# A change to a kernel

A Trainium2 kernel in raw Bass for eight cores. Each change is traced through the code before it is run; then its result is given, and at the end why.

## The inputs

From the reference program:

~~~python
kernel_name = 'mk_seq_preln_d1_jaxref_1024_b41d9e'
def setup_inputs(seed: int = 0):
    np.random.seed(seed)
    _w = jnp.asarray
    def _L0_attn_setup():
        import jax, jax.numpy as jnp
        import numpy as np
        BLOCK = 1024
        def _block_cumsum_flat(x):
            shape = x.shape
            flat = x.reshape(-1, BLOCK)
            y = jnp.cumsum(flat, axis=-1)
            return y.reshape(shape)
        key = jax.random.key(seed)
        k1, k2, k3 = jax.random.split(key, 3)
        b, s, h = (8, 4096, 1024)
        x = jax.random.normal(k1, (b, s, h), dtype=jnp.float32)
        bound = 1.0 / np.sqrt(h)
        W = jax.random.uniform(k2, (h, h), dtype=jnp.float32, minval=-bound, maxval=bound)
        bias = jax.random.uniform(k3, (h,), dtype=jnp.float32, minval=-bound, maxval=bound)
        return {'x': x, 'W': W, 'bias': bias}
    _L0_attn_in = _L0_attn_setup()
    def _L0_ffn_setup():
        import jax, jax.numpy as jnp
        import numpy as np
        D_IN, D_HID = (1024, 4096)
        def _ternary(key, shape):
            return jax.random.randint(key, shape, -1, 2).astype(jnp.float32)
        def _tlin(x, w, s):
            return jnp.einsum('bsi,oi->bso', x, w) * s
        key = jax.random.key(seed)
        ks = jax.random.split(key, 12)
        inv = lambda fan: 1.0 / np.sqrt(fan).astype(np.float32)
        return {'x': jax.random.normal(ks[0], (4, 2048, D_IN), dtype=jnp.float32), 'w1_w': _ternary(ks[1], (D_HID, D_IN)), 'w1_s': jax.random.uniform(ks[2], (D_HID,), dtype=jnp.float32) * inv(D_IN), 'w2_w': _ternary(ks[3], (D_HID, D_IN)), 'w2_s': jax.random.uniform(ks[4], (D_HID,), dtype=jnp.float32) * inv(D_IN), 'h1_w': _ternary(ks[5], (D_HID, D_HID)), 'h1_s': jax.random.uniform(ks[6], (D_HID,), dtype=jnp.float32) * inv(D_HID), 'h2_w': _ternary(ks[7], (D_HID, D_HID)), 'h2_s': jax.random.uniform(ks[8], (D_HID,), dtype=jnp.float32) * inv(D_HID), 'w3_w': _ternary(ks[9], (D_IN, D_HID)), 'w3_s': jax.random.uniform(ks[10], (D_IN,), dtype=jnp.float32) * inv(D_HID)}
    _L0_ffn_in = _L0_ffn_setup()
    _d = {
        "L0_attn_x": _L0_attn_in["x"],
        "L0_attn_W": _L0_attn_in["W"],
        "L0_attn_bias": _L0_attn_in["bias"],
        "L0_ffn_w1_w": _L0_ffn_in["w1_w"],
        "L0_ffn_w1_s": _L0_ffn_in["w1_s"],
        "L0_ffn_w2_w": _L0_ffn_in["w2_w"],
        "L0_ffn_w2_s": _L0_ffn_in["w2_s"],
        "L0_ffn_h1_w": _L0_ffn_in["h1_w"],
        "L0_ffn_h1_s": _L0_ffn_in["h1_s"],
        "L0_ffn_h2_w": _L0_ffn_in["h2_w"],
        "L0_ffn_h2_s": _L0_ffn_in["h2_s"],
        "L0_ffn_w3_w": _L0_ffn_in["w3_w"],
        "L0_ffn_w3_s": _L0_ffn_in["w3_s"],
    }
    _x0 = _d["L0_attn_x"]
    _d["L0_attn_x"] = jax.random.normal(jax.random.fold_in(jax.random.key(seed), 1), (8, 2048, 1024), dtype=_x0.dtype)
    del _x0
    return _d
~~~

## The kernel

This version passes the check below. Parts that the changes do not touch are left out, as marked.

~~~python
import numpy as np
import ml_dtypes
import concourse.bass as bass
import concourse.mybir as mybir
from contextlib import ExitStack
from concourse.bass_utils import run_bass_kernel_spmd
BF16NP = ml_dtypes.bfloat16
F32 = mybir.dt.float32
BF16 = mybir.dt.bfloat16
AF = mybir.ActivationFunctionType
ALU = mybir.AluOpType
ADD, SUB, MUL = ALU.add, ALU.subtract, ALU.mult
P = 128
C = 1024
HT = 512
NCH = 2
TPC = NCH * C
# ... lines 18 to 24 left out
SECOND_BANK = (5, 4)
NU = 52
NQ = 44
def first(n):
    return n % NU in (16, 32, 48)
def order_of(n):
    return ORDER_FIRST if first(n) else ORDER
def opener(n, p):
    return (OPENS_FIRST if first(n) else OPENS)[p]
def layer_of(i):
    return "w12" if i < 16 else "h1" if i < 32 else "h2" if i < 48 else "w3"
def group_of(n):
    c, i = divmod(n, NU)
    return NQ * c + (i // 2 if i < 16 else i - 8)
def last_unit(q):
    c, g = divmod(q, NQ)
    return NU * c + (2 * g + 1 if g < 8 else g + 8)
def doubled(n):
    c, i = divmod(n, NU)
    return (NU + 16) * c + (2 * (i + 1) if i < 16 else 16 + i + 1)
def pairs_upto(n):
    c, i = divmod(n, NU)
    return 16 * c + min(i + 1, 16)
def hidden_upto(n):
    c, i = divmod(n, NU)
    return 32 * c + max(0, min(i + 1, 48) - 16)
def outs_upto(n):
    c, i = divmod(n, NU)
    return 4 * c + max(0, i + 1 - 48)
def plain_upto(n):
    return n + 1 - outs_upto(n)
PLACES = {}
for _c, _first in ((0, dict(B11=1, B21=8, B22=3, B12=2, T1=2, T3=0, T2=5, T4=6, X=4, XT=7)),
                   (1, dict(B11=1, B21=2, B22=3, B12=8, T1=8, T3=4, T2=7, T4=6, X=5, XT=0))):
    PLACES[_c, "h1"] = dict(_first, free=(_first["X"], _first["XT"]))
    for _l, _n in (("h1", "h2"), ("h2", "w3")):
        _o = PLACES[_c, _l]
        PLACES[_c, _n] = dict(B11=_o["free"][0], B21=_o["free"][1], B12=_o["B11"], T1=_o["B11"], B22=_o["T2"],
                              T3=_o["T1"], T2=_o["B21"], T4=_o["T3"], free=(_o["B22"], _o["T4"]))
# ... lines 64 to 76 left out
NEXT = {"w12": "h1", "h1": "h2", "h2": "w3"}
RHS = {1: "B11", 2: "B21", 3: "B22", 4: "T4", 5: "T1", 6: "T2", 7: "T3"}
def tensor_order():
# ... lines 80 to 84 left out
    for n in range(NCH * NU):
        out += [("P", n, p) for p in order_of(n)]
# ... lines 87 to 89 left out
PE_AT = {k: i + 1 for i, k in enumerate(tensor_order())}
CHAINS = [k for k in tensor_order() if k[0] not in ("P", "H") or (k[0] == "H" and k[1:] not in ((0, 0), (0, 1), (0, 2)))
          or (k[0] == "P" and opener(k[1], k[2]) == k[2])]
CHAIN_AT = {k: i for i, k in enumerate(CHAINS)}
for _o in range(3):
    CHAIN_AT["H", 0, _o] = CHAIN_AT["H0", _o]
def build_nc():
    nc = bass.Bass("TRN2", target_bir_lowering=False)
    def din(name, shape, dt=F32):
        return nc.dram_tensor(name, shape, dt, kind="ExternalInput").ap()
# ... lines 100 to 111 left out
    ones_d = din("ones", [P, P], BF16)
    outT = nc.dram_tensor("outT", [1024, TPC], F32, kind="ExternalOutput").ap()
    x1d = nc.dram_tensor("x1d", [1024, TPC], F32, kind="Internal").ap()
    xnd = nc.dram_tensor("xnd", [P, 8192], BF16, kind="Internal").ap()
    sp12 = nc.dram_tensor("sp12", [P, 8192], BF16, kind="Internal").ap()
    sp22 = nc.dram_tensor("sp22", [P, 8192], BF16, kind="Internal").ap()
    with ExitStack() as stack:
        ec = stack.enter_context
        def sb(name, n, dt):
            return ec(nc.sbuf_tensor(name, [P, n], dt))
        def sem(name):
            return ec(nc.semaphore(name))
        sl = [sb("sl%d" % i, 8192, BF16) for i in range(9)]
# ... lines 125 to 130 stand in the diff
        sh1_sb = sb("sh1_sb", 32, F32)
        sh2_sb = sb("sh2_sb", 32, F32)
        s3_sb = sb("s3_sb", 8, F32)
        bias_sb = sb("bias_sb", 8, F32)
        cst = sb("cst", 3, F32)
        ps = [ec(nc.psum_tensor("ps%d" % i, [P, C], F32)) for i in range(4)]
        s_const, s_brow = sem("s_const"), sem("s_brow")
        s_wl = [sem("s_wl%d" % i) for i in range(ND)]
        s_x0l = [[sem("s_x0l%d_%d" % (h, i)) for i in range(ND)] for h in range(2)]
        s_x1l = [sem("s_x1l%d" % i) for i in range(ND)]
        s_x1 = [sem("s_x1_%d" % c) for c in range(NCH)]
        s_xnst, s_xnld = sem("s_xnst"), sem("s_xnld")
        s_w = [[sem("s_w%d_%d" % (i, b)) for b in range(4)] for i in range(2)]
        s_st12 = [sem("s_st12_%d" % i) for i in range(2)]
# ... lines 145 to 151 stand in the diff
        v_xbf, v_var, v_xc, v_xn = sem("v_xbf"), sem("v_var"), sem("v_xc"), sem("v_xn")
        v_t, v_x1 = sem("v_t"), sem("v_x1")
        v_S = {k: sem("v_S%d" % k) for k in (1, 2, 3, 4)}
        v_T = {k: sem("v_T%d" % k) for k in (1, 2, 3, 4)}
        v_X = {k: sem("v_X%d" % k) for k in (1, 2, 3, 4)}
        v_uD = sem("v_uD")
        v_u2, v_q, v_c22, v_c12, v_c21 = sem("v_u2"), sem("v_q"), sem("v_c22"), sem("v_c12"), sem("v_c21")
        v_r12, v_r21, v_r22 = sem("v_r12"), sem("v_r21"), sem("v_r22")
        e_c11 = sem("e_c11")
        a_sq, a_cast, a_mbf, a_msq = sem("a_sq"), sem("a_cast"), sem("a_mbf"), sem("a_msq")
        a_ln, a_exp = sem("a_ln"), sem("a_exp")
        a_s1, a_s1s = sem("a_s1"), sem("a_s1s")
        a_c22, a_c12, a_c21 = sem("a_c22"), sem("a_c12"), sem("a_c21")
        g_u0, g_u1 = sem("g_u0"), sem("g_u1")
        block = ec(nc.Block())
        def f32(t, lo, n):
            return t[:, lo // 2: lo // 2 + 2 * n].bitcast(F32)
        def x_t(c, i):
            return f32(sl[2 * c + i // 4], 4096 * (i % 4), C)
        def w_raw(i):
            return f32(sl[4 + i // 4], 4096 * (i % 4), C)
        def w_cum(i):
            return sl[6][:, i * C:(i + 1) * C]
        def xbf(c, i):
            return sl[7 + c][:, i * C:(i + 1) * C]
        def xb2(c, i):
            return sl[4 + c][:, i * C:(i + 1) * C]
        def sq(k, c, i):
            t = {(1, 0): raw[1], (1, 1): raw[0], (2, 0): raw[1], (2, 1): sl[0]}[k, c]
            return t[:, i * C:(i + 1) * C]
        def half(ap, h):
            return ap[:, h * HT:(h + 1) * HT]
        def msq(k, c, h):
            return f32(sl[8], 8192 + 2048 * h, HT) if (k, c) == (2, 1) else tmp[:, 2048 + 512 * h: 2560 + 512 * h]
        def var(k, c, h):
            if (k, c) == (2, 1):
                return f32(sl[8], 12288 + 2048 * h, HT)
            lo = C * (k == 1 and c == 1) + HT * h
            return tmp[:, lo:lo + HT]
        def root1(c):
            return tmp[:, C * c: C * c + C]
        mbf = tmp[:, 3072:3584].bitcast(BF16)
        rbf = (tmp[:, 3584:4096].bitcast(BF16), sl[7][:, 7168:8192])
        ones_row = sums[:, 0:C]
# ... lines 196 to 201 left out
        def lhs(q, p):
            if p in (1, 2, 4, 7):
                return blk(q, {1: 0, 2: 1, 7: 2, 4: 3}[p])
            return ssum({5: 1, 6: 2, 3: 4}[p])
        def x_blk(c, i, h, k0=0, k1=4):
            t = sl[PLACES[c, "h1"]["X"]]
            return t[:, (4 * i + k0) * C: (4 * i + k1) * C].rearrange("p (k t) -> p k t", t=C)[:, :, h * HT:(h + 1) * HT]
        def x_sum(c, k):
            t = sl[PLACES[c, "h1"]["XT"]]
            j = {2: 0, 3: 1, 4: 2}[k]
            return t[:, j * 2048:(j + 1) * 2048]
        def x_sum3(c, k):
            return x_sum(c, k).rearrange("p (k t) -> p k t", t=HT)
        def rhs_first(c, p, k):
            if p in (1, 2, 3, 5):
                i, h = {1: (0, 0), 2: (1, 0), 3: (1, 1), 5: (0, 1)}[p]
                return sl[PLACES[c, "h1"]["X"]][:, (4 * i + k) * C + h * HT: (4 * i + k) * C + (h + 1) * HT]
            return x_sum(c, {6: 2, 7: 3, 4: 4}[p])[:, k * HT:(k + 1) * HT]
        def opnd(c, layer, name, k0, k1=None):
            t = sl[PLACES[c, layer][name]]
            return t[:, k0 * HT:(k0 + 1 if k1 is None else k1) * HT]
        def big(c, j):
            return f32(sl[PLACES[c, "h1"]["T4"]], 4096 * j, C)
        def s1_big(c):
            return big(c, 0)
        def s1s_big(c):
            return big(c, 1)
        def u2_big(c):
            return big(c, 2)
        def q_big(c):
            return big(c, 3)
        c21_big, c22_big = tmp[:, 0:1024], tmp[:, 1024:2048]
        gate0 = tmp[:, 2048:2560].bitcast(BF16)
        gate1 = tmp[:, 2560:3072].bitcast(BF16)
        def stage12(k):
            return tmp[:, 256 * (k % 2): 256 * (k % 2) + 256].bitcast(BF16)
# ... lines 238 to 245 stand in the diff
            return bank(("P", n, opener(n, p)))
        def one_bank(n, p):
            return half(bank_of(n, p), 1 if first(n) and p in SECOND_BANK else 0)
        def read_out(key):
            if key[0] == "BIAS":
                return v_bias, 1
            if key[0] == "LN":
                return v_var, ln_no(*key[1:])
            if key[0] == "H0":
                return v_x1, key[1] + 1
            if key[0] == "H":
                return v_x1, 8 * key[1] + key[2] + 1
            n, p = key[1], key[2]
# ... lines 259 to 262 left out
            if p == 3:
                return v_c22, doubled(n)
# ... lines 265 to 274 left out
        def _(e):
# ... lines 276 to 278 left out
            for h in range(2):
                for i in range(ND):
                    e.dma_start(out=half(x_t(0, i), h), in_=xT[i * P:(i + 1) * P, h * HT:(h + 1) * HT]
                                ).then_inc(s_x0l[h][i], 16)
            for i in range(ND):
                e.dma_start(out=x_t(1, i), in_=xT[i * P:(i + 1) * P, C:2 * C]).then_inc(s_x1l[i], 16)
            for c in range(NCH):
                for i in range(ND):
                    e.wait_ge(v_x1, ND * c + i + 1)
                    e.dma_start(out=x1d[i * P:(i + 1) * P, c * C:(c + 1) * C], in_=x_t(c, i)).then_inc(s_x1[c], 16)
            e.wait_ge(v_xn, 16)
            e.dma_start(out=xnd, in_=sl[5][:, :]).then_inc(s_xnst, 16)
            def spill(n, k):
                c, i = divmod(n, NU)
                j = (i - 16) % 16
                m = hidden_upto(n)
                if j < 15:
                    e.wait_ge(a_c22, m)
                    e.dma_start(out=sp22[:, j * HT:(j + 1) * HT], in_=stage22(k)).then_inc(s_st22[k % 2], 16)
                    e.wait_ge(a_c12, m + 2 * pairs_upto(n))
                    e.dma_start(out=sp12[:, j * HT:(j + 1) * HT], in_=stage12(k)).then_inc(s_st12[k % 2], 16)
                    return
                nxt = NEXT[layer_of(i)]
                done = 15 * (m // 16)
                for t in range(2):
                    e.wait_ge(s_st12[t], 16 * ((done + 1 - t) // 2))
                e.wait_ge(s_pe, PE_AT["P", n, 1])
                for t, (k0, k1) in enumerate(SPILL_PARTS):
                    e.dma_start(out=opnd(c, nxt, "B12", k0, k1), in_=sp12[:, k0 * HT:k1 * HT]).then_inc(s_b12[t], 16)
                for t in range(2):
                    e.wait_ge(s_st22[t], 16 * ((done + 1 - t) // 2))
                e.wait_ge(s_pe, PE_AT["P", n, 6])
                for t, (k0, k1) in enumerate(SPILL_PARTS):
                    e.dma_start(out=opnd(c, nxt, "B22", k0, k1), in_=sp22[:, k0 * HT:k1 * HT]).then_inc(s_b22[t], 16)
            k = 0
            for c in range(NCH):
                for i in range(16, 48):
                    n = NU * c + i
                    spill(n, k)
                    k += i % 16 < 15
                    if i == 31:
                        for t in range(2):
                            e.wait_ge(s_b12[t], 16 * (2 * c + 1))
                            e.wait_ge(s_b22[t], 16 * (2 * c + 1))
                    if i == 47 and c == 0:
# ... lines 324 to 349 stand in the diff
                        e.wait_ge(ready, cnt)
                        e.dma_start(out=outT[o * P:(o + 1) * P, c * C + h * HT: c * C + (h + 1) * HT], in_=t
                                    ).then_inc(s_out[b], 16)
            for b in range(4):
                e.wait_ge(s_out[b], 16 * 8)
        @block.gpsimd
        def _(e):
            def load(q, b):
                c, g = divmod(q, NQ)
                src, r = (w12, g) if g < 8 else (h1w, g - 8) if g < 24 else (h2w, g - 24) if g < 40 else (w3w, g - 40)
                r = 4 * r + b
                e.dma_start(out=blk(q, b), in_=src[r * P:(r + 1) * P, :]).then_inc(s_w[q % 2][b], 16)
# ... lines 362 to 378 left out
            for c in range(NCH):
                for p in range(16):
                    n = NU * c + p
                    if n == 0:
                        e.wait_ge(s_x1[0], 128)
                        e.wait_ge(s_x1[1], 128)
                    e.wait_ge(v_c22, doubled(n))
                    e.wait_ge(a_c12, hidden_upto(n) + 2 * pairs_upto(n))
                    for h, name in enumerate(("B12", "B22")):
                        e.tensor_tensor(opnd(c, "h1", name, p), half(gate1, h), half(c22_big, h), MUL).then_inc(g_u1, 1)
                    e.wait_ge(v_c21, doubled(n))
                    for h, name in enumerate(("B11", "B21")):
                        e.tensor_tensor(opnd(c, "h1", name, p), half(gate0, h), half(c21_big, h), MUL).then_inc(g_u0, 1)
                    if p % 2 == 1:
                        refill(NQ * c + p // 2)
                for i in range(16, NU):
                    refill(group_of(NU * c + i))
        @block.tensor
        def _(e):
# ... lines 398 to 437 left out
                m.then_inc(s_pe, 1)
            def weights_ready(n, p):
                q = group_of(n)
                if p in (1, 2, 4):
                    e.wait_ge(s_w[q % 2][{1: 0, 2: 1, 4: 3}[p]], 16 * (q // 2 + 1))
                else:
                    e.wait_ge(v_S[{5: 1, 6: 2, 7: 3, 3: 4}[p]], q + 1)
            def chain_ready(n, p):
                if p == opener(n, p):
                    wait_banks(("P", n, p))
                elif first(n) and p in SECOND_BANK:
                    pass
# ... lines 450 to 456 stand in the diff
                    e.wait_ge(v_q, doubled(n))
                else:
                    e.wait_ge(v_c22, doubled(n))
            def first_layer(c, pr):
                n = NU * c + pr
                q = group_of(n)
                for p in ORDER:
                    weights_ready(n, p)
                    chain_ready(n, p)
                    if pr == 0 and p in (1, 2, 3):
                        if c == 0:
                            e.wait_ge(v_xn, ND)
                        else:
                            e.wait_ge(s_xnld, 16)
                    elif pr == 0:
                        e.wait_ge(v_X[{5: 1, 6: 2, 7: 3, 4: 4}[p]], c + 1)
                    for h in range(2):
                        for k in range(4):
                            j = ((2 * (pr % 2) + h) * 4 + k) * P
                            m = e.matmul(half(bank_of(n, p), h), lhs(q, p)[:, j:j + P], rhs_first(c, p, k),
                                         start=(p == opener(n, p) and k == 0), stop=(k == 3), skip_group_check=True)
                    m.then_inc(s_pe, 1)
            def operand_ready(n, p, k):
                c, i = divmod(n, NU)
                l = (i - 16) // 16
                if p == 4:
                    if k in (0, 8):
                        e.wait_ge(v_T[4], T_NO[4, c, l, k + 8])
                elif l == 0:
                    if k in (0, 15):
                        if p in (1, 2, 3):
                            e.wait_ge(g_u1 if p == 3 else g_u0, 2 * (16 * c + max(k + 1, 15)))
                        else:
                            t = {5: 1, 6: 2, 7: 3}[p]
                            e.wait_ge(v_T[t], T_NO[t, c, 0, max(k + 1, 15)])
                elif p == 1:
                    if k == 0:
                        e.wait_ge(e_c11, doubled(n - 1))
                elif p == 2:
                    if k in (0, 15):
                        e.wait_ge(a_c21, 32 * c + 16 * l - (k == 0))
                elif p == 3:
                    if k in (0, 8):
                        e.wait_ge(s_b22[k // 8], 16 * (2 * c + l))
                    if k == 15:
                        e.wait_ge(a_c22, 32 * c + 16 * l)
                elif p == 6:
                    if k in (0, 8):
                        e.wait_ge(v_T[2], T_NO[2, c, l, k + 8])
# ... lines 506 to 525 stand in the diff
                if o == 2:
                    norm(1, 0, 1)
                wait_banks(("H0", o))
                attn_half(0, o, 0)
            for o in range(3):
                attn_half(0, o, 1)
            for o in range(3, 6):
                attn(0, o)
            norm(1, 1, 0)
            norm(1, 1, 1)
            attn(0, 6)
            attn(0, 7)
            attn(1, 0)
# ... lines 539 to 543 left out
            for c in range(NCH):
# ... lines 545 to 549 left out
                for i in range(16, NU):
                    unit(NU * c + i)
        @block.vector
        def _(e):
            def variance(k, c, h):
                e.wait_ge(a_msq, ln_no(k, c, h))
                e.scalar_tensor_tensor(var(k, c, h), half(bank(("LN", k, c, h)), 1), INV_D, msq(k, c, h), MUL, SUB
# ... lines 557 to 574 left out
            def residual(c, o):
# ... lines 576 to 581 left out
                e.tensor_tensor(h[:, :], h[:, :], root1(c), MUL).then_inc(v_t, 1)
                e.wait_ge(v_t, ND * c + o + 1)
                e.scalar_tensor_tensor(x_t(c, o), h[:, :], bias_sb[:, o:o + 1], x_t(c, o), ADD, ADD).then_inc(v_x1, 1)
            def weight_sum(q, k):
# ... lines 586 to 593 left out
                elif k == 2:
# ... lines 595 to 599 left out
                elif k == 3:
# ... lines 601 to 609 left out
            def x_sums(c):
                if c == 0:
                    e.wait_ge(v_xn, 8)
                else:
                    e.wait_ge(s_xnld, 16)
# ... lines 615 to 620 left out
            def t3(c, layer, k0, k1):
                e.tensor_tensor(opnd(c, layer, "T3", k0, k1), opnd(c, layer, "B22", k0, k1),
                                opnd(c, layer, "B12", k0, k1), SUB).then_inc(v_T[3], 1)
            def t2(c, layer, k0, k1, no):
                e.wait_ge(v_T[3], no)
                e.tensor_tensor(opnd(c, layer, "T2", k0, k1), opnd(c, layer, "T3", k0, k1),
                                opnd(c, layer, "B11", k0, k1), ADD).then_inc(v_T[2], 1)
            def t1(c, layer, k0, k1):
                e.tensor_tensor(opnd(c, layer, "T1", k0, k1), opnd(c, layer, "B12", k0, k1),
                                opnd(c, layer, "B11", k0, k1), SUB).then_inc(v_T[1], 1)
            def t4(c, l):
                layer = ("h1", "h2", "w3")[l]
                for k0, k1 in ((0, 8), (8, 16)):
                    e.tensor_tensor(opnd(c, layer, "T4", k0, k1), opnd(c, layer, "B21", k0, k1),
                                    opnd(c, layer, "T2", k0, k1), SUB).then_inc(v_T[4], 1)
            def scale2(pr, h):
                return s2_sb[:, 2 * pr + h: 2 * pr + h + 1]
            def first_layer(c, pr):
                n = NU * c + pr
                A, B, D = bank_of(n, 1), bank_of(n, 6), bank_of(n, 5)
                e.wait_ge(s_pe, PE_AT["P", n, 6])
                e.wait_ge(a_s1, plain_upto(n))
                if n:
                    e.wait_ge(a_c12, hidden_upto(n - 1) + 2 * pairs_upto(n - 1))
                e.tensor_tensor(u2_big(c), B[:, :], s1_big(c), ADD).then_inc(v_u2, 1)
# ... lines 646 to 652 stand in the diff
                if pr % 2 == 0:
                    weight_sum(group_of(n), 4)
                else:
                    weight_sum(group_of(n) + 1, 1)
                    weight_sum(group_of(n) + 1, 2)
                e.wait_ge(s_pe, PE_AT["P", n, 7])
                e.wait_ge(v_q, doubled(n))
                if n:
                    e.wait_ge(g_u1, 2 * pairs_upto(n - 1))
                if pr == 0 and c:
                    for b in range(4):
                        e.wait_ge(s_out[b], 64)
                for h in range(2):
                    e.scalar_tensor_tensor(half(c22_big, h), half(B, h), scale2(pr, h), half(q_big(c), h),
                                           MUL, ADD).then_inc(v_c22, 1)
                e.wait_ge(s_pe, PE_AT["P", n, 3])
                e.wait_ge(v_u2, n + 1)
                e.tensor_tensor(u2_big(c), D[:, :], u2_big(c), ADD).then_inc(v_c12, 1)
                e.wait_ge(s_pe, PE_AT["P", n, 4])
                if n:
                    e.wait_ge(g_u0, 2 * pairs_upto(n - 1))
                for h in range(2):
                    e.scalar_tensor_tensor(half(c21_big, h), half(B, h), scale2(pr, h), half(s1s_big(c), h),
                                           MUL, ADD).then_inc(v_c21, 1)
                if pr == 15:
                    weight_sum(group_of(n) + 1, 4)
                    weight_sum(group_of(n) + 1, 3)
# ... lines 680 to 683 left out
            def hidden_sums(c, k0, k1):
                e.wait_ge(g_u1, 2 * (16 * c + k1))
                e.wait_ge(g_u0, 2 * (16 * c + k1))
                if k0 == 0 and c == 0:
                    e.wait_ge(s_xnst, 16)
                    e.wait_ge(s_pe, PE_AT["LN", 2, 1, 1])
                t3(c, "h1", k0, k1)
                t2(c, "h1", k0, k1, T_NO[3, c, 0, k1])
                t1(c, "h1", k0, k1)
            def hidden(n):
                c, i = divmod(n, NU)
                B, D = one_bank(n, 6), one_bank(n, 5)
                q = group_of(n)
                nxt, l = NEXT[layer_of(i)], i // 16
                m = hidden_upto(n)
# ... lines 699 to 701 left out
                e.wait_ge(a_c12, m - 1 + 2 * pairs_upto(n))
                e.tensor_tensor(u2_h, B, s1_h, ADD).then_inc(v_u2, 1)
# ... lines 704 to 706 left out
                e.wait_ge(a_c22, m - 1)
                e.tensor_tensor(q_h, D, s1_h, ADD).then_inc(v_q, 1)
# ... lines 709 to 713 left out
                e.wait_ge(v_q, doubled(n))
                e.tensor_tensor(q_h, B, q_h, ADD).then_inc(v_c22, 1)
# ... lines 716 to 720 left out
                e.wait_ge(v_u2, n + 1)
                e.tensor_tensor(u2_h, D, u2_h, ADD).then_inc(v_c12, 1)
# ... lines 723 to 728 left out
                e.tensor_tensor(s1_h, B, s1_h, ADD).then_inc(v_c21, 1)
                if last:
                    e.wait_ge(a_c22, m)
                    e.wait_ge(a_c12, m + 2 * pairs_upto(n))
                    t3(c, nxt, 15, 16)
                    e.wait_ge(e_c11, doubled(n))
                    t2(c, nxt, 0, 8, T_NO[3, c, l, 8])
                    t2(c, nxt, 8, 16, T_NO[3, c, l, 16])
                    t1(c, nxt, 0, 16)
            def hidden_first(n):
                c, i = divmod(n, NU)
                B, B2, D, D2 = (one_bank(n, p) for p in (6, 4, 3, 5))
                q = group_of(n)
                l = (i - 16) // 16
                m = hidden_upto(n)
                e.wait_ge(s_pe, PE_AT["P", n, 6])
                e.wait_ge(a_s1, plain_upto(n))
                e.wait_ge(a_c12, m - 1 + 2 * pairs_upto(n))
                e.tensor_tensor(u2_h, B, s1_h, ADD).then_inc(v_u2, 1)
                e.wait_ge(v_u2, n + 1)
                e.tensor_tensor(u2_h, D, u2_h, ADD).then_inc(v_uD, 1)
# ... lines 750 to 759 left out
                e.tensor_tensor(s1_h, B, s1_h, ADD).then_inc(v_q, 1)
                e.wait_ge(v_q, doubled(n))
                if i == 16:
                    e.wait_ge(g_u1, 2 * pairs_upto(n))
                if m > 1:
                    e.wait_ge(a_c22, m - 1)
                e.tensor_tensor(q_h, D2, s1_h, ADD).then_inc(v_c22, 1)
                weight_sum(q + 1, 1)
                weight_sum(q + 1, 2)
                e.wait_ge(s_pe, PE_AT["P", n, 4])
                e.wait_ge(v_c22, doubled(n))
                e.tensor_tensor(s1_h, B2, s1_h, ADD).then_inc(v_c21, 1)
            def outputs(n):
# ... lines 773 to 804 stand in the diff
                e.wait_ge(s_pe, PE_AT["P", n, 3])
                e.wait_ge(v_r12, outs_upto(n))
                e.scalar_tensor_tensor(x12, D, sa, x12, MUL, ADD).then_inc(v_c12, 1)
                e.wait_ge(s_pe, PE_AT["P", n, 4])
                e.wait_ge(v_r21, outs_upto(n))
                e.scalar_tensor_tensor(x21, B, sb_, x21, MUL, ADD).then_inc(v_c21, 1)
                if c == 0 and j == 1:
                    x_sums(1)
# ... lines 813 to 847 stand in the diff
                e.wait_ge(v_r21, outs_upto(n))
                e.scalar_tensor_tensor(x21, B2, sb_, x21, MUL, ADD).then_inc(v_c21, 1)
            e.memset(cst[:, 0:1], EPS)
            e.memset(cst[:, 1:2], -0.5)
            e.memset(cst[:, 2:3], 1.0)
            e.memset(ones_row, 1.0).then_inc(v_set, 1)
            e.wait_ge(v_set, 1)
            e.wait_ge(s_brow, 16)
            e.tensor_tensor_scan(bsum, ones_row[0:1, :], brow, 0.0, MUL, ADD).then_inc(v_bsum, 1)
            for i in range(ND):
                e.wait_ge(s_wl[i], 16)
                e.tensor_tensor_scan(w_cum(i), ones_row, w_raw(i), 0.0, MUL, ADD).then_inc(v_wcum, 1)
            for i in range(ND):
# ... lines 861 to 907 left out
            for c in range(NCH):
# ... lines 909 to 918 left out
                for i in range(16, NU):
                    n = NU * c + i
                    if i in (16, 32):
                        hidden_first(n)
                    elif i < 48:
                        hidden(n)
                    elif i == 48:
# ... lines 926 to 929 left out
        def _(e):
            for dst, src in ((ones_sb, ones_d), (s1_sb, s1c), (s2_sb, s2c), (sh1_sb, sh1c), (sh2_sb, sh2c), (s3_sb, s3c)):
# ... lines 932 to 938 left out
            def cast2(c, o):
                e.wait_ge(v_x1, ND * c + o + 1)
                e.activation(xb2(c, o), x_t(c, o), AF.Copy).then_inc(a_cast, 1)
                square(2, c, o)
            def mean_of(k, c, h):
# ... lines 944 to 947 left out
                e.activation(half(mbf, h), S, AF.Copy, scale=INV_D).then_inc(a_mbf, 1)
                e.activation(msq(k, c, h), S, AF.Square, scale=INV_D).then_inc(a_msq, 1)
            def root(k, c, h):
# ... lines 951 to 954 left out
                e.activation(v if k == 1 else half(rbf[c], h), v, AF.Exp, scale=cst[:, 1:2]).then_inc(a_exp, 1)
            def first_layer(c, pr):
                n = NU * c + pr
                A = bank_of(n, 1)
                e.wait_ge(s_pe, PE_AT["P", n, 1])
                if n:
                    e.wait_ge(v_u2, n)
                    e.wait_ge(v_c21, doubled(n - 1))
                e.activation(s1_big(c), A[:, :], AF.Copy).then_inc(a_s1, 1)
                for h in range(2):
                    e.activation(half(s1s_big(c), h), half(A, h), AF.Copy,
                                 scale=s2_sb[:, 2 * pr + h: 2 * pr + h + 1]).then_inc(a_s1s, 1)
                e.wait_ge(s_pe, PE_AT["P", n, 2])
                if n:
                    e.wait_ge(g_u0, 2 * pairs_upto(n - 1))
                for h in range(2):
                    e.activation(half(gate0, h), half(A, h), AF.Silu,
                                 scale=s1_sb[:, 2 * pr + h: 2 * pr + h + 1]).then_inc(e_c11, 1)
                e.wait_ge(v_c12, n + 1)
                if n:
                    e.wait_ge(g_u1, 2 * pairs_upto(n - 1))
                for h in range(2):
                    e.activation(half(gate1, h), half(u2_big(c), h), AF.Silu,
                                 scale=s1_sb[:, 2 * pr + h: 2 * pr + h + 1]).then_inc(a_c12, 1)
            def hidden(n, k):
                c, i = divmod(n, NU)
                j = i % 16
                nxt = NEXT[layer_of(i)]
                A = one_bank(n, 1)
# ... lines 984 to 986 left out
                if hidden_upto(n) > 1:
                    e.wait_ge(a_c21, hidden_upto(n) - 1)
                e.activation(s1_h, A, AF.Copy).then_inc(a_s1, 1)
                e.wait_ge(s_pe, PE_AT["P", n, 2])
                e.activation(opnd(c, nxt, "B11", j), A, AF.Gelu, scale=lo).then_inc(e_c11, 1)
                e.wait_ge(v_c22, doubled(n))
                if i == 16:
                    e.wait_ge(g_u0, 32 * (c + 1))
                if j < 15 and k >= 2:
                    e.wait_ge(s_st22[k % 2], 16 * (k // 2))
                e.activation(stage22(k) if j < 15 else opnd(c, nxt, "B22", 15), q_h, AF.Gelu, scale=hi).then_inc(a_c22, 1)
                e.wait_ge(v_c12, n + 1)
                if j < 15 and k >= 2:
                    e.wait_ge(s_st12[k % 2], 16 * (k // 2))
                e.activation(stage12(k) if j < 15 else opnd(c, nxt, "B12", 15), u2_h, AF.Gelu, scale=lo).then_inc(a_c12, 1)
                e.wait_ge(v_c21, doubled(n))
                e.activation(opnd(c, nxt, "B21", j), s1_h, AF.Gelu, scale=hi).then_inc(a_c21, 1)
            def outputs(n):
                j = n % NU - 48
# ... lines 1006 to 1013 stand in the diff
            for i in range(ND):
                square_half(i, 1)
            root(1, 0, 0)
            for i in range(2):
                e.wait_ge(s_x1l[i], 16)
                square(1, 1, i)
            mean_of(1, 0, 1)
            root(1, 0, 1)
            for i in range(2, ND):
                e.wait_ge(s_x1l[i], 16)
                square(1, 1, i)
            e.wait_ge(s_pe, PE_AT["LN", 1, 0, 1])
# ... lines 1026 to 1037 left out
            e.wait_ge(s_x1[0], 128)
# ... lines 1039 to 1042 left out
            for c in range(NCH):
# ... lines 1044 to 1054 left out
                for i in range(16, 48):
                    hidden(NU * c + i, k)
                    k += i % 16 < 15
                for i in range(48, NU):
                    outputs(NU * c + i)
    return nc
_NC_CACHE = None
def kernel(L0_attn_x, L0_attn_W, L0_attn_bias,
# ... lines 1063 to 1072 left out
    for r, w in enumerate((L0_ffn_w1_w, L0_ffn_w2_w)):
# ... lines 1074 to 1097 left out
~~~

## The check

Each version is built for the chip and then run in the instruction-level simulator with its race detector on. The run must end, and the outputs must be finite and agree with the reference within bounds. A version can fail by a data race, a semaphore race, a deadlock, NaN or inf, wrong values, a read of memory that it has not written, or a refusal by the build. The simulator fills memory that was never written with NaN and refuses most reads of bytes that still belong to an earlier tile. The race detector takes semaphore waits and drains, with what follows from them, as order. Queue order serves between TensorE's matmuls and transposes, except in the row-tile case below; on another engine it does not order a compute instruction's write after an earlier compute instruction's read, whatever the distance. It also counts as data races, when nothing orders them, two engines on one PSUM bank and 32-partition quadrant, reads included; two matmuls from different row tiles of one tiling mode into one bank and quadrant; and two Pool instructions in which different Q7 cores both read or both write the same 16 partitions, the cores being counted from each operand's start partition. A wait on an engine's compute instruction covers its earlier compute instructions. Most reads of SBUF or PSUM bytes last written under another tensor's name are refused, padding included.

## Change 1, to the kernel above

~~~diff
--- before.py
+++ after.py
@@ -125,6 +125,7 @@
         raw = [sb("raw%d" % i, 8192, BF16) for i in range(2)]
         sums = sb("sums", 3 * 2048, BF16)
         tmp = sb("tmp", 4096, F32)
+        x_more = sb("x_more", HT, F32)
         ones_sb = sb("ones_sb", P, BF16)
         s1_sb = sb("s1_sb", 32, F32)
         s2_sb = sb("s2_sb", 32, F32)
@@ -145,7 +146,7 @@
         s_st22 = [sem("s_st22_%d" % i) for i in range(2)]
         s_b12 = [sem("s_b12_%d" % i) for i in range(2)]
         s_b22 = [sem("s_b22_%d" % i) for i in range(2)]
-        s_rx = [sem("s_rx%d" % i) for i in range(4)]
+        s_rx = [[sem("s_rx%d_%d" % (t, i)) for i in range(4)] for t in range(2)]
         s_out = [sem("s_out%d" % i) for i in range(4)]
         s_pe = sem("s_pe")
         v_set, v_bsum, v_wcum, v_bias = sem("v_set"), sem("v_bsum"), sem("v_wcum"), sem("v_bias")
@@ -238,8 +239,12 @@
         def stage22(k):
             return tmp[:, 512 + 256 * (k % 2): 512 + 256 * (k % 2) + 256].bitcast(BF16)
         q_h, s1_h, u2_h = tmp[:, 1024:1536], tmp[:, 3072:3584], tmp[:, 3584:4096]
-        x11, x12, x21, x22 = (tmp[:, 512 * j: 512 * j + 512] for j in range(4))
-        s1a, s1b, u2_o, q_o = (tmp[:, 2048 + 512 * j: 2560 + 512 * j] for j in range(4))
+        def x_blocks(c, j):
+            if j % 2 == 0:
+                return [tmp[:, 512 * b: 512 * b + 512] for b in range(4)]
+            t = sl[PLACES[c, "w3"]["free"][1]]
+            return [x_more[:, :], tmp[:, 2560:3072], f32(t, 12288, HT), f32(t, 14336, HT)]
+        s1_o, u2_o, q_o = tmp[:, 2048:2560], tmp[:, 3072:3584], tmp[:, 3584:4096]
         def bank(key):
             return ps[CHAIN_AT[key] % 4]
         def bank_of(n, p):
@@ -324,26 +329,31 @@
                         for t in range(2):
                             e.wait_ge(s_b12[t], 32)
                             e.wait_ge(s_b22[t], 32)
+                def load_residual(j):
+                    for b, (t, oh, h) in enumerate(zip(x_blocks(c, j), (0, 0, 1, 1), (0, 1, 0, 1))):
+                        o = 4 * oh + j
+                        e.dma_start(out=t, in_=x1d[o * P:(o + 1) * P, c * C + h * HT: c * C + (h + 1) * HT]
+                                    ).then_inc(s_rx[j % 2][b], 16)
                 for j in range(4):
                     n = NU * c + 48 + j
-                    for b, (t, oh, h) in enumerate(((x11, 0, 0), (x12, 0, 1), (x21, 1, 0), (x22, 1, 1))):
-                        if j == 0:
-                            if b == 0:
-                                e.wait_ge(a_c22, hidden_upto(n))
-                                for c2 in range(c + 1):
-                                    e.wait_ge(s_x1[c2], 128)
-                                for t2 in range(2):
-                                    e.wait_ge(s_st12[t2], 16 * 15 * (c + 1))
-                                    e.wait_ge(s_st22[t2], 16 * 15 * (c + 1))
-                        else:
+                    if j == 0:
+                        e.wait_ge(a_c22, hidden_upto(n))
+                        for c2 in range(c + 1):
+                            e.wait_ge(s_x1[c2], 128)
+                        for t2 in range(2):
+                            e.wait_ge(s_st12[t2], 16 * 15 * (c + 1))
+                            e.wait_ge(s_st22[t2], 16 * 15 * (c + 1))
+                        load_residual(0)
+                        e.wait_ge(s_pe, PE_AT["P", n - 1, 4])
+                        load_residual(1)
+                        if c == 0:
+                            e.wait_ge(s_xnst, 16)
+                            e.dma_start(out=sl[PLACES[1, "h1"]["X"]][:, :], in_=xnd).then_inc(s_xnld, 16)
+                    elif j < 3:
+                        for b in range(4):
                             e.wait_ge(s_out[b], 16 * (4 * c + j))
-                        o = 4 * oh + j
-                        e.dma_start(out=t, in_=x1d[o * P:(o + 1) * P, c * C + h * HT: c * C + (h + 1) * HT]
-                                    ).then_inc(s_rx[b], 16)
-                    if j == 0 and c == 0:
-                        e.wait_ge(s_xnst, 16)
-                        e.wait_ge(s_pe, PE_AT["P", NU - 5, 4])
-                        e.dma_start(out=sl[PLACES[1, "h1"]["X"]][:, :], in_=xnd).then_inc(s_xnld, 16)
+                        load_residual(j + 1)
+                    x11, x12, x21, x22 = x_blocks(c, j)
                     for b, t, oh, h, ready, cnt in ((0, x11, 0, 0, e_c11, doubled(n)), (3, x22, 1, 1, v_c22, doubled(n)),
                                                     (1, x12, 0, 1, v_c12, n + 1), (2, x21, 1, 0, v_c21, doubled(n))):
                         o = 4 * oh + j
@@ -450,7 +460,7 @@
                 elif p == 2:
                     e.wait_ge(a_s1, plain_upto(n))
                     if layer_of(n % NU) in ("w12", "w3"):
-                        e.wait_ge(a_s1s, 2 * (pairs_upto(n) + outs_upto(n)))
+                        e.wait_ge(a_s1s, 2 * pairs_upto(n) + outs_upto(n))
                 elif p == 7:
                     e.wait_ge(v_u2, n + 1)
                 elif p == 3:
@@ -506,20 +516,30 @@
                 elif k == 0:
                     t = {5: 1, 7: 3}[p]
                     e.wait_ge(v_T[t], T_NO[t, c, l, 16])
+            def product(n, p, ks):
+                c, i = divmod(n, NU)
+                for k in ks:
+                    if first(n):
+                        operand_ready(n, p, k)
+                    opens = p == opener(n, p) or (first(n) and p in SECOND_BANK)
+                    m = e.matmul(one_bank(n, p), lhs(group_of(n), p)[:, k * P:(k + 1) * P],
+                                 opnd(c, layer_of(i), RHS[p], k),
+                                 start=(opens and k == 0), stop=(k == 15), skip_group_check=True)
+                return m
             def unit(n):
-                c, i = divmod(n, NU)
-                q = group_of(n)
-                for p in order_of(n):
+                products = order_of(n)
+                if n % NU == 16:
+                    for p in (1, 3):
+                        weights_ready(n, p)
+                        chain_ready(n, p)
+                        product(n, p, range(15))
+                    for p in (1, 3):
+                        product(n, p, [15]).then_inc(s_pe, 1)
+                    products = products[2:]
+                for p in products:
                     weights_ready(n, p)
                     chain_ready(n, p)
-                    for k in range(16):
-                        if first(n):
-                            operand_ready(n, p, k)
-                        opens = p == opener(n, p) or (first(n) and p in SECOND_BANK)
-                        m = e.matmul(one_bank(n, p), lhs(q, p)[:, k * P:(k + 1) * P],
-                                     opnd(c, layer_of(i), RHS[p], k),
-                                     start=(opens and k == 0), stop=(k == 15), skip_group_check=True)
-                    m.then_inc(s_pe, 1)
+                    product(n, p, range(16)).then_inc(s_pe, 1)
             bias_columns()
             norm(1, 0, 0)
             for o in range(3):
@@ -646,7 +666,7 @@
                 if pr % 2 == 0:
                     weight_sum(group_of(n), 3)
                 e.wait_ge(s_pe, PE_AT["P", n, 5])
-                e.wait_ge(a_s1s, 2 * (pairs_upto(n) + outs_upto(n)))
+                e.wait_ge(a_s1s, 2 * pairs_upto(n) + outs_upto(n))
                 for h in range(2):
                     e.scalar_tensor_tensor(half(q_big(c), h), half(D, h), scale2(pr, h), half(s1s_big(c), h),
                                            MUL, ADD).then_inc(v_q, 1)
@@ -773,32 +793,33 @@
                 c, i = divmod(n, NU)
                 j = i - 48
                 A, B, D = (one_bank(n, p) for p in (1, 6, 5))
+                x11, x12, x21, x22 = x_blocks(c, j)
                 sa, sb_ = s3_sb[:, j:j + 1], s3_sb[:, 4 + j:5 + j]
-                w = 16 * (4 * c + j + 1)
+                w = 16 * (2 * c + j // 2 + 1)
                 q = group_of(n)
                 e.wait_ge(s_pe, PE_AT["P", n, 6])
-                e.wait_ge(a_s1s, 2 * (pairs_upto(n) + outs_upto(n)))
+                e.wait_ge(a_s1s, 2 * pairs_upto(n) + outs_upto(n))
                 e.wait_ge(v_c12, n)
-                e.scalar_tensor_tensor(u2_o, B, sa, s1a, MUL, ADD).then_inc(v_u2, 1)
+                e.tensor_tensor(u2_o, B, s1_o, ADD).then_inc(v_u2, 1)
                 weight_sum(q, 3)
                 weight_sum(q, 4)
                 e.wait_ge(s_pe, PE_AT["P", n, 5])
                 e.wait_ge(v_c22, doubled(n - 1))
-                e.scalar_tensor_tensor(q_o, D, sb_, s1b, MUL, ADD).then_inc(v_q, 1)
+                e.tensor_tensor(q_o, D, s1_o, ADD).then_inc(v_q, 1)
                 if q + 1 < NCH * NQ:
                     weight_sum(q + 1, 1)
                     weight_sum(q + 1, 2)
                 e.wait_ge(s_pe, PE_AT["P", n, 2])
-                e.wait_ge(s_rx[0], w)
+                e.wait_ge(s_rx[j % 2][0], w)
                 e.scalar_tensor_tensor(x11, A, sa, x11, MUL, ADD).then_inc(e_c11, 1)
-                e.wait_ge(s_rx[3], w)
+                e.wait_ge(s_rx[j % 2][3], w)
                 e.wait_ge(v_q, doubled(n))
-                e.tensor_tensor(x22, x22, q_o, ADD).then_inc(v_r22, 1)
-                e.wait_ge(s_rx[1], w)
+                e.scalar_tensor_tensor(x22, q_o, sb_, x22, MUL, ADD).then_inc(v_r22, 1)
+                e.wait_ge(s_rx[j % 2][1], w)
                 e.wait_ge(v_u2, n + 1)
-                e.tensor_tensor(x12, x12, u2_o, ADD).then_inc(v_r12, 1)
-                e.wait_ge(s_rx[2], w)
-                e.tensor_tensor(x21, x21, s1b, ADD).then_inc(v_r21, 1)
+                e.scalar_tensor_tensor(x12, u2_o, sa, x12, MUL, ADD).then_inc(v_r12, 1)
+                e.wait_ge(s_rx[j % 2][2], w)
+                e.scalar_tensor_tensor(x21, s1_o, sb_, x21, MUL, ADD).then_inc(v_r21, 1)
                 e.wait_ge(s_pe, PE_AT["P", n, 7])
                 e.wait_ge(v_r22, outs_upto(n))
                 e.scalar_tensor_tensor(x22, B, sb_, x22, MUL, ADD).then_inc(v_c22, 1)
@@ -813,35 +834,36 @@
             def outputs_first(n):
                 c, i = divmod(n, NU)
                 A, B, B2, D, D2 = (one_bank(n, p) for p in (1, 6, 4, 3, 5))
+                x11, x12, x21, x22 = x_blocks(c, 0)
                 sa, sb_ = s3_sb[:, 0:1], s3_sb[:, 4:5]
-                w = 16 * (4 * c + 1)
+                w = 16 * (2 * c + 1)
                 q = group_of(n)
                 e.wait_ge(s_pe, PE_AT["P", n, 6])
-                e.wait_ge(a_s1s, 2 * (pairs_upto(n) + outs_upto(n)))
+                e.wait_ge(a_s1s, 2 * pairs_upto(n) + outs_upto(n))
                 e.wait_ge(a_c12, hidden_upto(n) + 2 * pairs_upto(n))
-                e.scalar_tensor_tensor(u2_o, B, sa, s1a, MUL, ADD).then_inc(v_u2, 1)
-                e.wait_ge(s_rx[1], w)
+                e.tensor_tensor(u2_o, B, s1_o, ADD).then_inc(v_u2, 1)
+                e.wait_ge(s_rx[0][1], w)
                 e.scalar_tensor_tensor(x12, D, sa, x12, MUL, ADD).then_inc(v_uD, 1)
                 e.wait_ge(a_c21, hidden_upto(n))
                 e.wait_ge(v_T[2], T_NO[2, c, 2, 16])
                 t4(c, 2)
-                e.wait_ge(s_rx[0], w)
+                e.wait_ge(s_rx[0][0], w)
                 e.scalar_tensor_tensor(x11, A, sa, x11, MUL, ADD).then_inc(e_c11, 1)
                 e.wait_ge(v_u2, n + 1)
                 e.wait_ge(v_uD, 3 * (c + 1))
-                e.tensor_tensor(x12, x12, u2_o, ADD).then_inc(v_r12, 1)
+                e.scalar_tensor_tensor(x12, u2_o, sa, x12, MUL, ADD).then_inc(v_r12, 1)
                 e.wait_ge(s_pe, PE_AT["P", n, 5])
                 e.wait_ge(v_r12, outs_upto(n))
                 e.scalar_tensor_tensor(x12, D2, sa, x12, MUL, ADD).then_inc(v_c12, 1)
-                e.wait_ge(s_rx[3], w)
+                e.wait_ge(s_rx[0][3], w)
                 e.scalar_tensor_tensor(x22, D2, sb_, x22, MUL, ADD).then_inc(v_r22, 1)
                 e.wait_ge(s_pe, PE_AT["P", n, 7])
-                e.scalar_tensor_tensor(q_o, B, sb_, s1b, MUL, ADD).then_inc(v_q, 1)
+                e.tensor_tensor(q_o, B, s1_o, ADD).then_inc(v_q, 1)
                 e.wait_ge(v_q, doubled(n))
                 e.wait_ge(v_r22, outs_upto(n))
-                e.tensor_tensor(x22, x22, q_o, ADD).then_inc(v_c22, 1)
-                e.wait_ge(s_rx[2], w)
-                e.tensor_tensor(x21, x21, q_o, ADD).then_inc(v_r21, 1)
+                e.scalar_tensor_tensor(x22, q_o, sb_, x22, MUL, ADD).then_inc(v_c22, 1)
+                e.wait_ge(s_rx[0][2], w)
+                e.scalar_tensor_tensor(x21, q_o, sb_, x21, MUL, ADD).then_inc(v_r21, 1)
                 weight_sum(q + 1, 1)
                 weight_sum(q + 1, 2)
                 e.wait_ge(s_pe, PE_AT["P", n, 4])
@@ -1006,8 +1028,7 @@
                 A = one_bank(n, 1)
                 e.wait_ge(s_pe, PE_AT["P", n, 1])
                 e.wait_ge(v_c21, doubled(n - 1))
-                e.activation(s1a, A, AF.Copy, scale=s3_sb[:, j:j + 1]).then_inc(a_s1s, 1)
-                e.activation(s1b, A, AF.Copy, scale=s3_sb[:, 4 + j:5 + j]).then_inc(a_s1s, 1)
+                e.activation(s1_o, A, AF.Copy).then_inc(a_s1s, 1)
             for i in range(ND):
                 square_half(i, 0)
             mean_of(1, 0, 0)
~~~

### Trace

1. Hunks in order:
 - `x_more`: a new 2 KiB SBUF tensor.
 - `s_rx`: becomes [2][4].
 - `x_blocks(c, j)`: even j in `tmp` 0:2048. Odd j in `x_more`, `tmp` 2560:3072 and the last 4 KiB of `sl[PLACES[c,"w3"]["free"][1]]`. `s1a`/`s1b` become `s1_o`.
 - Sync: residual loads run one unit ahead.
 - PE `chain_ready`: a new `a_s1s` count.
 - PE `product`/`unit`: at n%52==16, products 1 and 3 run k 0..14 each, then k=15 each.
 - Vector `first_layer`: the same new count.
 - `outputs`, `outputs_first`: scales move to the adds into x; `w` changes.
 - ACT `outputs`: one unscaled copy.

2. Space. `sl` 147456 + `raw` 32768 + `sums` 12288 + `tmp` 16384 = 208896 bytes. `x_more` gives 210944, `ones_sb` 211200, the scale and bias tensors 211776, `cst` 211788. Against about 208 KiB = 212992 (the Trainium skill's SBUF size table), some 1200 bytes remain. Semaphores come to about 112, against the 256 on the core, of which some are reserved. It fits, narrowly.

3. Which slot is `free[1]`?
 - Chunk 0: h1 free (4,7); h2 B11=4, B21=7, B22=5, T4=0, free (3,6); w3 B11=3, B21=6, B12=4, B22=8, T3=1, T2=7, T4=2, free (5,0). So `sl[0]`, which was h2's T4.
 - Chunk 1: h2 T4=4, and w3 uses 3,6,5,2,1,0,8 with free (7,4). So `sl[4]`, again h2's T4.
 - `f32(t, 12288, HT)` and `f32(t, 14336, HT)` cover elements 6144:8192, ending exactly at the slot's end.
 - T4's only reader is product 4; its last h2 reading is unit n-1 = 47 or 99. `e.wait_ge(s_pe, PE_AT["P", n - 1, 4])` stands before `load_residual(1)`, and those matmuls waited on the Vector writes. Ordered.

4. Does chunk 1's XT, also `sl[0]`, collide? `x_sums(1)` runs at c=0, j=1 while units 1 and 3 hold residuals there. `x_sum` takes `t[:, j*2048:(j+1)*2048]` for j 0..2, elements 0:6144. The residuals hold 6144:8192, so the two are disjoint. Later chunk 1 puts h2's B21 in slot 0; ACT writes it at unit 68 onward, long after Vector's `s_out` 64 wait in its first layer, which is linked through `v_c12` to ACT.

5. `tmp` 2560:3072 was gate1, then s1b. Before the chunk's first odd load, Pool's gate1 reads are covered: Vector `hidden_first` at i=16 waits `g_u1`, increments `v_c22`, ACT waits for it, and sync waits `a_c22`. After chunk 0, ACT writes gate1 only after `v_c12`, which Vector issues behind `e.wait_ge(s_out[b], 64)`. c22_big and c21_big also follow that wait. gate0 lies on `s1_o`; ACT waits `v_c21` of the previous unit first. `x_more` is touched only by residual traffic; chunk 1's load follows the same `s_out` chain.

6. The load loop.
 - j=0 loads units 0 and 1. j=1 waits `s_out` at 16(4c+1), then loads unit 2 over unit 0. j=2 waits 16(4c+2), then loads unit 3 over unit 1. j=3 loads nothing.
 - `s_rx[0]`: chunk 0 gives 16, 32, chunk 1 gives 48, 64; `w` = 16*(2c + j//2 + 1) asks for the same. `s_rx[1]` matches.
 - Each load follows the out DMA, and so the Vector wait, of the previous load on that semaphore, so no two loads share a semaphore in flight.
 - Output DMAs for j=2 and j=3 may both be in flight on `s_out[b]`, because j=3 no longer waits for 48. No wait asks for 48: the next is 64, which needs every increment, then 80 and 96, and finally 128.
 - Removed waits: `s_xnst` and the product-4 wait before the xnd load are kept in moved form, with NU-5 = 47 = n-1.

7. `a_s1s` now rises by 2 per pair and by 1 per output unit. n=0 needs 2; n=48 needs 33; n=51 needs 36; n=52 needs 34+4 = 38; n=100 needs 64+5 = 69. ACT reaches each. All five printed waits agree. `read_out`'s middle lines are left out.

8. Arithmetic. `u2_o` = B + A, then x12 + sa*u2_o, equals the earlier sa*B + sa*A. The same holds for `q_o` with sb, and x21 takes sb*s1_o or sb*q_o. Every tensor_tensor has one PSUM input and one SBUF input, which the engine allows.

9. Overwrites in the output units.
 - `u2_o` lies on `s1_h`, still read by ACT's last Gelu (`a_c21`). The `a_s1s` wait at n=48 is for an ACT instruction issued after it, so it covers it.
 - Unit 49 writes `q_o` after unit 48's `v_r21` read of it. ACT's copy for 49 waits `v_c21` of 48, which follows the `v_r21` wait, and Vector waits that `a_s1s`.
 - `s1_o` is rewritten only after the previous unit's `v_c21`, which follows `v_r21`, the last read. In steady units `v_c12` and `v_c22` guard `u2_o` and `q_o`.

10. PE split at unit 16. `products[2:]` supposes ORDER_FIRST begins 1, 3; its definition is left out. Printed lines fit: product 2 waits ACT's copy of product 1, and `hidden_first` reads D (product 3) after waiting only for product 6. `s_pe` increments come in order 1, 3, matching `PE_AT` under that order.

11. Can the split deadlock? Product 1's increment now waits for product 3's readiness. `v_S[4]` for group 8 comes from Vector's pr==15 tail, and `g_u0`/`g_u1` 30 and 32 come from pairs 14 and 15. Product 3's bank is that of a chain four earlier. With three chains per first-layer unit that chain belongs to unit 15. None of these depends on unit 16, so there is no cycle.

12. Does interleaving damage accumulation? Products 1 and 3 open consecutive chains, so different `ps` tensors. `start` is set only at k=0, and clearing is per bank (the Trainium skill's PSUM rule), so k=15 accumulates onto its own sum. `operand_ready` at k=0 asks 15 pairs and at k=15 asks 16, covering rows 0..14 and then 15.

13. No fault was found. The riskiest new access is the odd residual in the last quarter of the free slot, closed by the wait on product 4 of unit n-1 and by `x_sum` ending at element 6144. Left over are the narrow space margin and the unseen ORDER_FIRST. The forecast is a pass.

Verdict before the run: it passes the check (chance of passing: 85 in 100).

### Result

The version passed the check. It also gave the right result on a Trainium2 chip.

## Why change 1 passed

A near version failed with a semaphore race:

~~~text
SemaphoreRace: DVE (I-15189) waits for semaphore $155 s_rx1 >= 16, which can be met by SP (I-268) (incremented it to 16) and also by SP (I-273) (incremented it to 32): on hardware the wait may pass after either.
~~~

From that version to this one:

~~~diff
--- before.py
+++ after.py
@@ -147,5 +147,5 @@
         s_b12 = [sem("s_b12_%d" % i) for i in range(2)]
         s_b22 = [sem("s_b22_%d" % i) for i in range(2)]
-        s_rx = [sem("s_rx%d" % i) for i in range(4)]
+        s_rx = [[sem("s_rx%d_%d" % (t, i)) for i in range(4)] for t in range(2)]
         s_out = [sem("s_out%d" % i) for i in range(4)]
         s_pe = sem("s_pe")
@@ -334,5 +334,5 @@
                         o = 4 * oh + j
                         e.dma_start(out=t, in_=x1d[o * P:(o + 1) * P, c * C + h * HT: c * C + (h + 1) * HT]
-                                    ).then_inc(s_rx[b], 16)
+                                    ).then_inc(s_rx[j % 2][b], 16)
                 for j in range(4):
                     n = NU * c + 48 + j
@@ -796,5 +796,5 @@
                 x11, x12, x21, x22 = x_blocks(c, j)
                 sa, sb_ = s3_sb[:, j:j + 1], s3_sb[:, 4 + j:5 + j]
-                w = 16 * (4 * c + j + 1)
+                w = 16 * (2 * c + j // 2 + 1)
                 q = group_of(n)
                 e.wait_ge(s_pe, PE_AT["P", n, 6])
@@ -811,13 +811,13 @@
                     weight_sum(q + 1, 2)
                 e.wait_ge(s_pe, PE_AT["P", n, 2])
-                e.wait_ge(s_rx[0], w)
+                e.wait_ge(s_rx[j % 2][0], w)
                 e.scalar_tensor_tensor(x11, A, sa, x11, MUL, ADD).then_inc(e_c11, 1)
-                e.wait_ge(s_rx[3], w)
+                e.wait_ge(s_rx[j % 2][3], w)
                 e.wait_ge(v_q, doubled(n))
                 e.scalar_tensor_tensor(x22, q_o, sb_, x22, MUL, ADD).then_inc(v_r22, 1)
-                e.wait_ge(s_rx[1], w)
+                e.wait_ge(s_rx[j % 2][1], w)
                 e.wait_ge(v_u2, n + 1)
                 e.scalar_tensor_tensor(x12, u2_o, sa, x12, MUL, ADD).then_inc(v_r12, 1)
-                e.wait_ge(s_rx[2], w)
+                e.wait_ge(s_rx[j % 2][2], w)
                 e.scalar_tensor_tensor(x21, s1_o, sb_, x21, MUL, ADD).then_inc(v_r21, 1)
                 e.wait_ge(s_pe, PE_AT["P", n, 7])
@@ -837,5 +837,5 @@
                 x11, x12, x21, x22 = x_blocks(c, 0)
                 sa, sb_ = s3_sb[:, 0:1], s3_sb[:, 4:5]
-                w = 16 * (4 * c + 1)
+                w = 16 * (2 * c + 1)
                 q = group_of(n)
                 e.wait_ge(s_pe, PE_AT["P", n, 6])
@@ -843,10 +843,10 @@
                 e.wait_ge(a_c12, hidden_upto(n) + 2 * pairs_upto(n))
                 e.tensor_tensor(u2_o, B, s1_o, ADD).then_inc(v_u2, 1)
-                e.wait_ge(s_rx[1], w)
+                e.wait_ge(s_rx[0][1], w)
                 e.scalar_tensor_tensor(x12, D, sa, x12, MUL, ADD).then_inc(v_uD, 1)
                 e.wait_ge(a_c21, hidden_upto(n))
                 e.wait_ge(v_T[2], T_NO[2, c, 2, 16])
                 t4(c, 2)
-                e.wait_ge(s_rx[0], w)
+                e.wait_ge(s_rx[0][0], w)
                 e.scalar_tensor_tensor(x11, A, sa, x11, MUL, ADD).then_inc(e_c11, 1)
                 e.wait_ge(v_u2, n + 1)
@@ -856,5 +856,5 @@
                 e.wait_ge(v_r12, outs_upto(n))
                 e.scalar_tensor_tensor(x12, D2, sa, x12, MUL, ADD).then_inc(v_c12, 1)
-                e.wait_ge(s_rx[3], w)
+                e.wait_ge(s_rx[0][3], w)
                 e.scalar_tensor_tensor(x22, D2, sb_, x22, MUL, ADD).then_inc(v_r22, 1)
                 e.wait_ge(s_pe, PE_AT["P", n, 7])
@@ -863,5 +863,5 @@
                 e.wait_ge(v_r22, outs_upto(n))
                 e.scalar_tensor_tensor(x22, q_o, sb_, x22, MUL, ADD).then_inc(v_c22, 1)
-                e.wait_ge(s_rx[2], w)
+                e.wait_ge(s_rx[0][2], w)
                 e.scalar_tensor_tensor(x21, q_o, sb_, x21, MUL, ADD).then_inc(v_r21, 1)
                 weight_sum(q + 1, 1)
~~~

The change is safest to doubt where residual loads run one unit ahead. `load_residual(0)` and `load_residual(1)` are issued with only `e.wait_ge(s_pe, PE_AT["P", n - 1, 4])` between them, and that does not wait for the first load. The line that keeps it right is `.then_inc(s_rx[j % 2][b], 16)`. Each parity has its own semaphores, and within a chunk the next load of that parity comes behind `e.wait_ge(s_out[b], 16 * (4 * c + j))`, hence after Vector's wait on the earlier one. Chunk 1's first two loads come behind the `e.wait_ge(ready, cnt)` waits of chunk 0's output units, with the same effect.

The near version used `s_rx[b]`. Its message names `s_rx1 >= 16`, met by I-268 or I-273. At 16 the only Vector wait on that semaphore is in `outputs_first` of chunk 0. The two SP instructions take the count to 16 and to 32, so they are the first two b = 1 loads, those of units 48 and 49: five apart, for four loads and the wait between them. Vector could then read `x12` before its own load had landed.

The message gives the rule for the race. The Trainium skill's DMA page gives the same for the chip: one semaphore per in-flight slot, since two DMAs in flight can fill each other's count. The kernel before the change shared `s_rx[b]` safely, because each later load of a chunk first waited for `s_out[b]`, and chunk 1's first load came behind the waits on chunk 0's results.

The trace in hindsight. The forecast was right. Step 6 decided it: "no two loads share a semaphore in flight", with `s_rx[0]` reaching 16, 32, 48, 64 against the same `w`. The near version broke exactly that.

Step 7 has one false count, "All five printed waits agree". There are four: in `chain_ready`, Vector's `first_layer`, `outputs` and `outputs_first`. Its values 2, 33, 36, 38 and 69 recount correctly. Step 9 calls `v_r21` the last read of `s1_o`; in unit 48 that read is the earlier `v_q` add, and `v_r21` reads `q_o`, so the order it claims still holds.

Steps 10 and 11 rest on left-out `ORDER_FIRST` and on the openers; step 7 leaves `read_out`'s middle open. The pass settles these for the checker, along with the roughly 1200 bytes left in step 2. Step 13 ranks the odd residual's slot as riskiest, though the run points to the semaphore that step 6 had closed.

To carry over. When DMA loads are moved one iteration ahead, check that two loads in flight never increment the same semaphore where a wait asks for the earlier one alone: each must then have its own, or the later must be ordered after the wait on the earlier or after the earlier's increments. Recompute the wait's count for the split semaphores.
